# A change to a kernel

A Trainium2 kernel in raw Bass. Each change is traced through the code before it is run; then its result is given, and at the end why.

## The inputs

From the reference program:

~~~python
kernel_name = 'mk_lm_tower_d2_tok_ids2048_r4_48239a'
~~~

The reference program's inputs, by name, type and shape:

~~~text
x: int32 [8, 256]
L0_tok_Wq: float32 [4, 512, 128]
L0_tok_Wk: float32 [4, 512, 128]
L0_attn_Wr: float32 [2048, 512]
L0_attn_Wk: float32 [2048, 512]
L0_attn_Wv: float32 [2048, 512]
L0_attn_Wo: float32 [512, 2048]
L0_attn_time_decay: float32 [16, 128]
L0_attn_time_first: float32 [16, 128]
L0_attn_time_mix_k: float32 [1, 1, 512]
L0_attn_time_mix_v: float32 [1, 1, 512]
L0_attn_time_mix_r: float32 [1, 1, 512]
L0_ffn_w1: float32 [2048, 512]
L0_ffn_b1: float32 [2048]
L0_ffn_w2: float32 [512, 2048]
L0_ffn_b2: float32 [512]
L1_attn_Wq: float32 [512, 2048]
L1_attn_Wk: float32 [512, 2048]
L1_attn_Wv: float32 [512, 2048]
L1_attn_Wo: float32 [2048, 512]
L1_ffn_lut: float32 [16]
L1_ffn_gate_idx: int32 [1376, 512]
L1_ffn_up_idx: int32 [1376, 512]
L1_ffn_down_idx: int32 [512, 1376]
~~~

## The kernel

This version passes the check below. Parts that the changes do not touch are left out, as marked.

~~~python
from contextlib import ExitStack
import concourse.bass as bass
from concourse import mybir
ALU = mybir.AluOpType
ACT = mybir.ActivationFunctionType
AX = mybir.AxisListType
F32 = mybir.dt.float32
F16 = mybir.dt.float16
BF16 = mybir.dt.bfloat16
I32 = mybir.dt.int32
I16 = mybir.dt.int16
P = 128
B, S, D = 8, 256, 512
KT = D // P
NTOK = B * S
NT = NTOK // P
CH = 512
NC = NTOK // CH
TPC = CH // P
LAYERS = 4
HEADS = 16
FF = 2048
GLU = 1376
PW = 2048
EPS = 1e-5
SCALE = float(P) ** -0.5
RG = 2
R_GROUPS = HEADS // RG
F_GROUPS = FF // (4 * P)
M_GROUPS = HEADS // 4
# ... lines 31 to 34 left out
G_COLS = sum(2 * a + b for a, b in zip(G_WIDTH, D_WIDTH))
WORK = 7430
DEC = 264
DEC_BLOCKS = G_COLS // DEC
DEC_PER_PAIR = DEC_BLOCKS // (R_GROUPS // 2)
# ... lines 40 to 50 left out
def build(nc, a):
    with ExitStack() as ctx:
# ... lines 53 to 57 left out
        planes = sb("planes", [P, 6, KT * NTOK], F16)
# ... lines 59 to 65 left out
        wdec = sb("wdec", [P, HEADS], F32)
        wtmp = sb("wtmp", [P, HEADS], F32)
        cur = sb("cur", [P, 2, 8], F32)
        lutx = sb("lutx", [P, 8], I32)
        stat = sb("stat", [P, TPC, 6], F32)
        mv = sb("mv", [P, NT, 2], F32)
        rstd = sb("rstd", [P, NT], F32)
        half = sb("half", [P, TPC], F32)
# ... lines 74 to 79 left out
        ps = ctx.enter_context(nc.psum_tensor("ps", [P, 8, 512], F32))
        dec_dram = a["glu_dec"]
        def w32(at, n):
            return work[:, at:at + n]
        def w16(at, n):
            return work[:, at:at + n // 2].bitcast(F16)
        def act_T(plane):
            return planes[:, plane, :].rearrange("p (k t) -> p k t", k=KT)
        tokT = [act_T(0), act_T(1)]
        def encR(half_, tt):
            at = (tt % TPC) * NTOK + (tt // TPC) * CH
            return planes[:, 2 + half_, at:at + D]
        setup32 = planes[:, 4:6, :].rearrange("p a b -> p (a b)").bitcast(F32)
        qs = [w16(i * 256, CH) for i in range(2)]
        ks = [w16(512 + i * 256, CH) for i in range(2)]
        prob = w32(1024, 768)
        pT = [w16(1792 + i * 384, 768) for i in range(2)]
# ... lines 97 to 103 left out
        dec_chain = sem("dec_chain")
# ... lines 105 to 108 left out
        to_ps, to_hi, to_free = sem("to_ps"), sem("to_hi"), sem("to_free")
        tow_done = sem("tow_done")
        ln_stat, ln_rstd, ln_x_ready, ln_T, ln_hi, ln_done = (sem(x) for x in ("ln_stat", "ln_rstd", "ln_x_ready", "ln_T", "ln_hi", "ln_done"))
        mix_tmp, mix_y, mix_hi, mix_lo, mix_lo_v = (sem(x) for x in ("mix_tmp", "mix_y", "mix_hi", "mix_lo", "mix_lo_v"))
        r_ps, k2_ps, v_ps = sem("r_ps"), sem("k2_ps"), sem("v_ps")
        r_sb, k_sb, kv_sb, scan_done, s_sb, o32_sb, o_hi, o_lo = (sem(x) for x in ("r_sb", "k_sb", "kv_sb", "scan_done", "s_sb", "o32_sb", "o_hi", "o_lo"))
        wo_ps, wo_acc = sem("wo_ps"), sem("wo_acc")
        idx_in, dec_out = sem("idx_in"), sem("dec_out")
# ... lines 117 to 122 left out
        te, ve, se, ge = nc.tensor, nc.vector, nc.scalar, nc.gpsimd
# ... lines 124 to 126 left out
        def weight_slot(stage, g):
# ... lines 128 to 131 left out
            b_slot = planes[:, 2:4, :].rearrange("p a b -> p (a b)")
            return b_slot if g % 2 == 0 else wa[:, :]
        def halves(slot, piece, n=PW):
            at = piece * 2 * PW
            return [slot[:, at:at + n], slot[:, at + PW:at + PW + n]]
        def pe_project(u, bank, done, w, x, between=None):
# ... lines 138 to 158 left out
        def pe_transpose_probs(pe, u):
            pe.wait_ge(probs, u + 1)
            for b in range(2):
                for i in range(3):
                    at = b * 384 + i * P
                    mm = te.transpose(ps[:, 4 + b, i * P:i * P + P], prob[:, at:at + P], ident[:, :])
            mm.then_inc(pT_ps, 1)
        def act_q(act, u):
            act.wait_ge(q_ps, u + 1)
            se.activation(qs[0], ps[:, 0, :], ACT.Copy, scale=SCALE).then_inc(q_hi, 1)
        def act_k(act, u):
            act.wait_ge(k_ps, u + 1)
            se.activation(ks[0], ps[:, 1, :], ACT.Copy).then_inc(k_hi, 1)
# ... lines 172 to 181 left out
        def act_exp(act, u):
            act.wait_ge(row_max, u + 1)
            for b in range(2):
                se.activation(prob[:, b * 384:b * 384 + P], ps[:, 2, b * P:b * P + P], ACT.Exp,
                              bias=nmax[:, b:b + 1], accum_out=rsum[:, b:b + 1])
                last = se.activation(prob[:, b * 384 + P:b * 384 + 384], ps[:, 3, b * S:b * S + S], ACT.Exp,
                                     bias=nmax[:, 2 + b:3 + b], accum_out=rsum[:, 2 + b:3 + b])
            last.then_inc(exps, 1)
        def dve_norm(dve, u):
# ... lines 191 to 193 left out
            for b in range(2):
# ... lines 195 to 197 left out
                last = ve.tensor_scalar(x, x, rinv[:, 2 + b:3 + b], None, ALU.mult)
            last.then_inc(probs, 1)
        pT_view = ps[:, 4:6, 0:384]
        def act_pT(act, u):
            act.wait_ge(pT_ps, u + 1)
            se.activation(pT[0].rearrange("p (b k) -> p b k", b=2), pT_view, ACT.Copy).then_inc(pT_hi, 1)
# ... lines 204 to 207 left out
        def tok_project(pe, l, u, c, q, bank, done, between=None):
# ... lines 209 to 213 left out
            def w(i, kt):
                at = base + i * 4096 + q * 512 + kt * P
                if isinstance(l, int):
                    return wa[:, at + l * 1024:at + l * 1024 + P]
                return wa[:, bass.ds(l * 1024 + at, P)]
            pe_project(u, bank, done, w, lambda j, kt: tokT[j][:, kt, c * CH:c * CH + CH], between)
        TOK_OUT = [("T", i) for i in range(KT)] + [("R", i) for i in (1, 0, 3, 2)]
        TOK_BANK = [0, 1, 6, 7] * 2
        def tok_out_mm(pe, u, c, last_layer):
            pe.wait_ge(pT_split, u + 1)
            pe.wait_ge(enc_lo_rows, 4 * (c + 1))
            outs = TOK_OUT[4:] if last_layer else TOK_OUT
            for n, (kind, i) in enumerate(outs):
                bank = TOK_BANK[n]
                pe.wait_ge(to_free, (96 + 4 * c + n + 1) if last_layer else u * 8 + n + 1)
                if kind == "T":
                    for b in range(2):
                        k0 = c * TPC + 2 * b
# ... lines 232 to 237 left out
                else:
                    b, late = i // 2, i % 2
                    k0 = c * TPC + 2 * b
                    terms = [(k0, P if late else 0)] + ([(k0 + 1, S)] if late else [])
                    for z, (kk, at) in enumerate(terms):
                        for m, (x, y) in enumerate(PASSES):
                            mm = te.matmul(ps[:, bank, :], pT[y][:, b * 384 + at:b * 384 + at + P], encR(x, kk),
                                           start=(z == 0 and m == 0), stop=(z == len(terms) - 1 and m == 2))
                mm.then_inc(to_ps, 1)
        def tok_dst(c, n, half_):
            kind, i = TOK_OUT[n]
            if kind == "T":
                return tokT[half_][:, i, c * CH:c * CH + CH]
            return encR(half_, c * TPC + i)
        def ln_x(e):
            if e < 32:
                x = planes[:, 4 + e % 4 // 2, :].bitcast(F32).rearrange("p (k t) -> p k t", k=KT)
                at = ((NC - 1) * CH if e < 16 else 0) // 2
                return x[:, 2 * (e % 2):2 * (e % 2) + 2, at:at + CH // 2]
# ... lines 257 to 259 left out
        def ln_dve_chunk(dve, f, c, chain):
            for j in range(TPC):
                ins = ve.bn_stats(stat[:, j, :], h[:, c * TPC + j, :])
            chain(ins)
            for j in range(TPC):
                ins = ve.bn_aggr(mv[:, c * TPC + j, :], stat[:, j, :])
            chain(ins)
            ve.tensor_scalar(rstd[:, c * TPC:c * TPC + TPC], mv[:, c * TPC:c * TPC + TPC, 1], EPS, None, ALU.add).then_inc(ln_stat, 1)
        def ln_pool_chunk(pool, f, c):
            pool.wait_ge(ln_stat, 4 * f + c + 1)
            r = rstd[:, c * TPC:c * TPC + TPC]
            ge.tensor_tensor(r, r, half[:, :], ALU.pow).then_inc(ln_rstd, 1)
        def ln_dve_x(dve, f, c, j):
            e = 16 * f + 4 * c + j
            tt = c * TPC + j
            if j == 0:
                dve.wait_ge(ln_rstd, 4 * f + c + 1)
            if e >= 4:
                dve.wait_ge(ln_T, e - 3)
            ve.tensor_scalar(ln_x(e), h[:, tt, :].rearrange("p (k t) -> p k t", k=2), mv[:, tt, 0:1], rstd[:, tt:tt + 1], ALU.subtract,
                             ALU.mult).then_inc(ln_x_ready, 1)
        def ln_pe(pe, f, c, j):
# ... lines 282 to 287 left out
            mm.then_inc(ln_T, 1)
        def ln_act(act, f, c, j):
            e = 16 * f + 4 * c + j
            tt = c * TPC + j
            act.wait_ge(ln_T, e + 1)
            src = ln_bank(e).rearrange("p (k t) -> p k t", k=KT)
            se.activation(tokT[0][:, :, tt * P:tt * P + P], src, ACT.Copy).then_inc(ln_hi, 1)
        def ln_dve_lo(dve, f, c, j):
            e = 16 * f + 4 * c + j
            tt = c * TPC + j
# ... lines 298 to 301 left out
        def ln_chunk(eng, part, f, c):
            for j in range(TPC):
                part(eng, f, c, j)
        def last_pair(eng, p, pairs):
            return eng.If(p > pairs - 2)
        def first_pair(eng, p):
            return eng.If(p < 1)
        O_RW, O_FF, O_GL = 0, 4 * NC * R_GROUPS, 4 * NC * (R_GROUPS + F_GROUPS)
# ... lines 310 to 320 left out
        mix_out = [w32(at, 512) for at in (2560, 3072, 6664)]
# ... lines 322 to 325 left out
        oT = [[[w16(2564 + ((par_ * 2 + m) * 2 + i) * 256, 512) for i in range(2)] for m in range(RG)] for par_ in range(2)]
# ... lines 327 to 331 left out
        def rw_w(slot, what, i, kt, m):
            at = (what % 2) * 1024 + kt * RG * P + m * P
            return halves(slot, what // 2)[i][:, at:at + P]
        def rw_wo(slot, i, m):
            at = 1024 + m * D
            return halves(slot, 1)[i][:, at:at + D]
# ... lines 338 to 341 left out
        RW_PAIRS, FF_PAIRS, MO_PAIRS = R_GROUPS // 2, F_GROUPS // 2, M_GROUPS // 2
        def at_most(value, most):
            if isinstance(value, int):
                return value
            return nc.s_assert_within(value, 0, most, skip_runtime_bounds_check_because="the last pair skips the branch")
        class Maybe:
            def __init__(self, eng, cond):
                self.eng, self.cond = eng, cond
            def __enter__(self):
                self.inner = None
                if self.cond is not None:
                    self.inner = self.eng.If(self.cond)
# ... lines 354 to 357 left out
        def rw_pe_proj(pe, p, s, m):
# ... lines 359 to 363 left out
            if not (isinstance(p, int) and s == 0):
                pe.wait_ge(r_sb, n - 1)
                pe.wait_ge(k_sb, n - 1)
                pe.wait_ge(kv_sb, n - 1)
            for what, done in ((0, r_ps), (1, k2_ps), (2, v_ps)):
                for kt in range(KT):
                    for z, (i, j) in enumerate(PASSES):
                        mm = te.matmul(ps[:, 3 * m + what, :], rw_w(slot, what, i, kt, m),
                                       mix[what][j][:, kt, c * CH:c * CH + CH], start=(kt == 0 and z == 0),
# ... lines 373 to 380 left out
        def rw_act(act, p, s):
            for m in range(RG):
# ... lines 383 to 387 left out
                se.activation(r_buf, ps[:, 3 * m, :], ACT.Sigmoid).then_inc(r_sb, 1)
                act.wait_ge(k2_ps, n + 1)
                if not first:
                    act.wait_ge(kv_sb, n)
                se.activation(k_buf, ps[:, 3 * m + 1, :], ACT.Copy).then_inc(k_sb, 1)
# ... lines 393 to 395 left out
                se.activation(oT[s % 2][m][0], o_buf, ACT.Copy).then_inc(o_hi, 1)
        def rw_dve(dve, p, s, m):
            g = s // 4
            if s % 4 == 0 and m == 0:
                col = at_most(p * 4 + 2 * g, HEADS - 2)
# ... lines 401 to 404 left out
            dve.wait_ge(k_sb, n + 1)
            dve.wait_ge(v_ps, n + 1)
            ve.tensor_tensor(kv_buf[:, :, 1:257], k_buf.rearrange("p (b t) -> p b t", b=2),
                             ps[:, 3 * m + 2, :].rearrange("p (b t) -> p b t", b=2), ALU.mult).then_inc(kv_sb, 1)
            dve.wait_ge(kv_sb, n + 1)
# ... lines 410 to 419 left out
        def rw_dve_acc(dve, p, s, m):
            for j in (2 * m, 2 * m + 1):
                accumulate(dve, O_RW + p * 32 + 4 * s + j, 6 + j % 2, (s % 4) * TPC + j)
        def dec_block(dve, p, i):
            k = [0]
            def done(ins, apart=False):
                k[0] += 1
                ins.then_inc(dec_chain, 1)
                value = p * (DEC_PER_PAIR * DEC_OPS) + i * DEC_OPS + k[0] + 1
                if apart:
                    wait_apart(dve, dec_chain, value)
                else:
                    dve.wait_ge(dec_chain, value)
            lut = par[:, C_LUT:C_LUT + 16].bitcast(I32)
            def leaf(j):
                return ve.tensor_scalar(dec_v[:, j, :].bitcast(I32), dec_idx, lutx[:, j:j + 1], lut[:, 2 * j:2 * j + 1],
                                        ALU.bitwise_and, ALU.bitwise_xor)
            dve.wait_ge(dec_chain, p * (DEC_PER_PAIR * DEC_OPS) + i * DEC_OPS + 1)
            dve.wait_ge(idx_in, p * (16 * DEC_PER_PAIR) + 16 * (i + 1))
            done(ve.tensor_copy(dec_m[2], dec_idx))
            ve.tensor_scalar(dec_m[0], dec_m[2], 2, None, ALU.bitwise_and)
            ve.tensor_scalar(dec_m[1], dec_m[2], 4, None, ALU.bitwise_and)
            done(ve.tensor_scalar(dec_idx, dec_idx, 31, 31, ALU.logical_shift_left, ALU.arith_shift_right))
            ve.tensor_scalar(dec_m[2], dec_m[2], 8, None, ALU.bitwise_and)
            for j in range(1, 8):
                leaf(j)
            dve.wait_ge(dec_out, p * (16 * DEC_PER_PAIR) + 16 * (i + 1))
            done(leaf(0), apart=True)
            for b, n in ((0, 4), (1, 2), (2, 1)):
                pairs = dec_v[:, 0:8:8 // (2 * n), :].rearrange("p (n two) c -> p n two c", two=2)
                mask = dec_m[b].rearrange("p (n c) -> p n c", n=1).to_broadcast([P, n, DEC])
                ins = ve.copy_predicated(pairs[:, :, 0, :], mask, pairs[:, :, 1, :])
                if n > 1:
                    done(ins, apart=True)
            k[0] += 1
            assert k[0] == DEC_OPS
            ins.then_inc(dec_chain, 1)
        DEC_OPS = 6
        def rw_pool(pool, p, s):
            for m in range(RG):
                n = p * 16 + 2 * s + m
                pool.wait_ge(s_sb, n + 1)
                pool.wait_ge(r_sb, n + 1)
                ge.tensor_tensor(o_buf, o_buf, r_buf, ALU.mult).then_inc(o32_sb, 1)
                pool.wait_ge(o_hi, n + 1)
                ge.tensor_tensor(oT[s % 2][m][1], o_buf, oT[s % 2][m][0], ALU.subtract).then_inc(o_lo, 1)
        def split(pool, k, before, dst, nth, n=PW):
            wait_apart(pool, stg_full[k], 16 + before * 16)
            ge.tensor_scalar(dst[0], stg[:, k, 0:n], 1.0, 0.0, ALU.mult, ALU.add).then_inc(pool_chain, 1)
# ... lines 469 to 475 stand in the diff
            slot = weight_slot("ffn", g)
            if c == 0:
                pe.wait_ge(w_ready, p * 4 + WR_FF + 2 * g + 2)
            for m in range(4):
                n = p * 32 + 4 * s + m
                if not (isinstance(p, int) and s == 0):
                    pe.wait_ge(g32, n - 3)
                for kt in range(KT):
                    at = kt * CH + m * P
                    for x in range(2):
                        mm = te.matmul(ps[:, m, :], slot[:, at:at + P], tokT[x][:, kt, c * CH:c * CH + CH],
                                       start=(kt == 0 and x == 0), stop=(kt == KT - 1 and x == 1))
                mm.then_inc(h_ps, 1)
        def ff_pe_out(pe, p, s):
            slot = weight_slot("ffn", s // 4)
            pe.wait_ge(g_lo, p * 32 + 4 * s + 4)
            for j in range(TPC):
                out_tile(pe, O_FF + p * 32 + 4 * s + j, 6 + j % 2,
                         [(gT[s % 2][m][x][:, j * P:j * P + P], slot[:, PW + m * D:PW + m * D + D]) for m in range(4) for x in range(2)])
        def ff_act(act, p, s):
            g = s // 4
            if s % 4 == 0:
                act.wait_ge(par_cur, 2 * RW_PAIRS + p * 2 + g + 1)
            for m in range(4):
                n = p * 32 + 4 * s + m
                first = isinstance(p, int) and s == 0
                act.wait_ge(h_ps, n + 1)
                if not (first and m < 2):
                    act.wait_ge(g_lo, n - 1)
                se.activation(f32_buf[m % 2], ps[:, m, :], ACT.Gelu, bias=cur[:, g, m:m + 1]).then_inc(g32, 1)
                act.wait_ge(g32, n + 1)
                if m == 0 and not (isinstance(p, int) and s < 1):
                    act.wait_ge(wo_ps, O_FF + p * 32 + 4 * s)
                se.activation(gT[s % 2][m][0], f32_buf[m % 2], ACT.Copy).then_inc(g_hi, 1)
        def ff_dve(dve, p, s):
# ... lines 511 to 515 left out
            for m in range(4):
                n = p * 32 + 4 * s + m
                dve.wait_ge(g_hi, n + 1)
                ve.tensor_tensor(gT[s % 2][m][1], f32_buf[m % 2], gT[s % 2][m][0], ALU.subtract).then_inc(g_lo, 1)
        def ff_dve_acc(dve, p, s):
            for j in range(TPC):
                accumulate(dve, O_FF + p * 32 + 4 * s + j, 6 + j % 2, (s % 4) * TPC + j)
# ... lines 523 to 532 left out
        MU = LAYERS * NC
        vT = [[planes[:, 4, (q * 2 + i) * 2048:(q * 2 + i) * 2048 + 2048].rearrange("p (t d) -> p t d", t=TPC) for i in range(2)] for q in range(2)]
        oH = [[[planes[:, 5, ((q * 4 + j) * 2 + i) * 512:((q * 4 + j) * 2 + i) * 512 + 512] for i in range(2)] for j in range(4)] for q in range(2)]
# ... lines 536 to 538 left out
        def mo_q(pe, p, s, j, which, between=None):
# ... lines 540 to 542 left out
            pe_project(u, which, k_ps if which else q_ps,
                       lambda i, kt: halves(slot, which)[i][:, kt * CH + j * P:kt * CH + j * P + P],
                       lambda i, kt: tokT[i][:, kt, c * CH:c * CH + CH], between)
        def mo_v(pe, p, s, j):
# ... lines 547 to 553 left out
            tt = c * TPC + j
            for kt in range(KT):
                for z, (x, y) in enumerate(PASSES):
                    mm = te.matmul(ps[:, VB, :], tokT[x][:, kt, tt * P:tt * P + P], halves(slot, 2)[y][:, kt * CH:kt * CH + CH],
# ... lines 558 to 610 left out
        def mo_act_v(act, p, s, j):
            n = p * 32 + 4 * s + j
            act.wait_ge(mv_ps, n + 1)
            se.activation(vT[s % 2][0][:, j, :], ps[:, VB, :], ACT.Copy).then_inc(mv_hi, 1)
        def mo_act(act, p, s, j, nround, nstep, rcond, scond):
# ... lines 616 to 625 left out
            se.activation(oH[s % 2][j][0], ps[:, OB, :], ACT.Copy).then_inc(mo_hi, 1)
# ... lines 627 to 632 left out
        def mo_dve_acc(dve, p, s, tt):
            dve.wait_ge(mw_ps, p * 32 + 4 * s + tt + 5)
            x = h[:, ((s - 1) % 4) * TPC + tt, :]
# ... lines 636 to 654 left out
        GL_T = [(g, c) for g in range(3) for c in range(NC)]
# ... lines 656 to 658 left out
        hT = [[[w16(1024 + ((q * 4 + m) * 2 + i) * 256, 512) for i in range(2)] for m in range(4)] for q in range(2)]
        def gl_rows(g, m):
            return G_LAST if g == 2 and m == 2 else P
        def gl_pe_proj(pe, t):
# ... lines 663 to 666 left out
            for m in range(G_TILES[g]):
# ... lines 668 to 670 left out
                W = G_TILES[g] * P
                for piece, done in ((0, ga_ps), (1, up_ps)):
                    bank = 2 * (n % 2) + piece
                    for kt in range(KT):
                        for z, (i, j) in enumerate(PASSES):
                            at = kt * W + m * P
                            mm = te.matmul(ps[:, bank, :], halves(slot, piece)[i][:, at:at + P],
                                           tokT[j][:, kt, c * CH:c * CH + CH], start=(kt == 0 and z == 0),
                                           stop=(kt == KT - 1 and z == 2))
                    mm.then_inc(done, 1)
        def gl_pe_out(pe, t):
# ... lines 682 to 684 left out
            for j in range(TPC):
# ... lines 686 to 690 left out
        def gl_act(act, t):
            g, c = GL_T[t]
            for m in range(G_TILES[g]):
# ... lines 694 to 697 left out
                se.activation(sg_buf[n % 2], ps[:, 2 * (n % 2), :], ACT.Silu).then_inc(silu_sb, 1)
# ... lines 699 to 701 left out
                se.activation(hT[t % 2][m][0], sg_buf[n % 2], ACT.Copy).then_inc(gl_hi, 1)
# ... lines 703 to 711 left out
        def mix_act_copy(act, f, c, j):
            e = 16 * f + 4 * c + j
            act.wait_ge(ln_T, e + 1)
# ... lines 715 to 718 left out
            b, at = j // 2, 1 + (j % 2) * P
            src = ln_bank(e).rearrange("p (k t) -> p k t", k=KT)
            se.activation(xT32[:, :, b, at:at + P], src, ACT.Copy).then_inc(ln_done, 1)
# ... lines 722 to 735 left out
        def mix_dst(e, i):
            c, r = e // 12, e % 12
            return mix[r % 3][i][:, r // 3, c * CH:c * CH + CH]
# ... lines 739 to 757 left out
        def mix_act(act, c):
            for e, kt, w in mix_ops(c):
                act.wait_ge(mix_y, e + 1)
                se.activation(mix_dst(e, 0), mix_out[e % 3], ACT.Copy).then_inc(mix_hi, 1)
        TOK_HALF = 4
        def tok_pe(pe, l, c, nxt):
            u = l * 4 + c
            if nxt is not None:
                pe.wait_ge(to_free, 96 + 4 * c + 2 if isinstance(l, int) else u * 8 + 2)
                tok_project(pe, nxt[0], u + 1, nxt[1], 0, 0, q_ps)
                tok_project(pe, nxt[0], u + 1, nxt[1], 1, 1, k_ps)
            pe_transpose_probs(pe, u)
            if isinstance(l, int) and c > 0:
                ln_chunk(pe, ln_pe, 0, c - 1)
            if nxt is not None:
                pe_scores(pe, u + 1)
            if isinstance(l, int) and c > 0:
                pe.wait_ge(ln_done, 4 * c)
            tok_out_mm(pe, u, c, isinstance(l, int) and l == LAYERS - 1)
        def tok_act(act, l, c, nxt):
            u = l * 4 + c
            last = isinstance(l, int) and l == LAYERS - 1
            if nxt is not None:
                act_q(act, u + 1)
                act_k(act, u + 1)
            act_pT(act, u)
            if last and c > 0:
                ln_chunk(act, mix_act_copy, 0, c - 1)
            def out(n):
                act.wait_ge(to_ps, u * 8 + n + 1)
                se.activation(tok_dst(c, n, 0), ps[:, TOK_BANK[n], :], ACT.Copy).then_inc(to_hi, 1)
            if not last:
                out(0), out(1)
            if nxt is not None:
                act_exp(act, u + 1)
# ... lines 793 to 798 stand in the diff
                k = c
                act.wait_ge(stg_full[k], l * 16 + 16 * (P_ABS // 2 + 1))
                se.activation(stg[:, k, :], stg[:, k, :], ACT.Abs, accum_out=wabs(l, k)).then_inc(abs_done, 1)
        def wabs(l, k):
            return wsum[:, k * 4 + l:k * 4 + l + 1] if isinstance(l, int) else wsum[:, bass.ds(l + k * 4, 1)]
        def tok_dve(dve, l, c, nxt, chain):
            u = l * 4 + c
            last = isinstance(l, int) and l == LAYERS - 1
            if nxt is not None:
                dve_q(dve, u + 1)
                dve_k(dve, u + 1)
            if last and c > 0:
                ln_chunk(dve, ln_dve_x, 0, c - 1)
            dve_pT(dve, u)
            if nxt is not None:
                dve_max(dve, u + 1)
# ... lines 815 to 833 stand in the diff
                ln_dve_chunk(dve, 0, c, chain)
        def tower(eng, body, encode=None, before_last=None):
            with eng.Fori(0, LAYERS - 1) as l:
                for c in range(NC):
                    body(eng, l, c, (l, c + 1) if c < NC - 1 else (l + 1, 0))
                    if c == 0 and encode is not None:
                        with first_pair(eng, l):
                            encode(NC - 1)
            if before_last is not None:
                before_last()
            for c in range(NC):
                body(eng, LAYERS - 1, c, (LAYERS - 1, c + 1) if c < NC - 1 else None)
        def steps8(eng, pairs, own, nxt):
            with eng.Fori(0, pairs) as p:
                for s in range(8):
                    if s < 7:
                        nxt(eng, p, s + 1)
                    else:
                        with eng.If(p < pairs - 1):
                            nxt(eng, p + 1, 0)
                    own(eng, p, s)
        row = setup32[:, 0:D]
        peT = setup32[:, D:D + KT * S].rearrange("p (k t) -> p k t", k=KT)
        pe_rows = setup32[:, D + KT * S:D + KT * S + 2 * D].rearrange("p (a d) -> p a d", a=2)
        tok_cols = setup32[:, 2560:2560 + NTOK].bitcast(I32)
        tok_rows_i = setup32[:, 4608:4624].bitcast(I32)
        tok_rows = setup32[:, 4624:4640]
        ones = w32(7200, P)
        mask32 = work[:, 6000:6132]
        iota = work[:, 6128:6132]
        def enc_dst(e, half_):
            c, n = e // 8, e % 8
            return tokT[half_][:, n, c * CH:c * CH + CH] if n < 4 else encR(half_, c * TPC + n - 4)
        block = ctx.enter_context(nc.Block())
        @block.sync
        def _(sp):
            sp.dma_start(mask32, a["consts"][:, P:P + 132]).then_inc(consts_in, 16)
            sp.dma_start(setup32[:, 0:1536], a["consts"][:, K_ROW:K_ROW + 1536]).then_inc(consts_in, 16)
            sp.dma_start(tok_cols[:, 0:CH], a["tok_cols"][:, 0:CH]).then_inc(consts_in, 16)
# ... lines 873 to 877 left out
            sp.dma_start(tok_cols[:, CH:NTOK], a["tok_cols"][:, CH:NTOK]).then_inc(rest_in, 16)
# ... lines 879 to 884 left out
                    sp.wait_ge(w_ready, LAYERS - 1 + i)
                else:
                    sp.wait_ge(abs_done, i - 1)
                sp.dma_start(stg[:, i % 2, :], a["ff_w"][i]).then_inc(stg_full[i % 2], 16)
            for i in range(4):
                if i < 2:
                    sp.wait_ge(abs_done, 2 * F_GROUPS - 1 + i)
                else:
                    sp.wait_ge(w_ready, WR_RW + i - 1)
                sp.dma_start(stg[:, i % 2, :], a["rw_w"][i]).then_inc(stg_full[i % 2], 16)
            sp.wait_ge(mix_lo, 8 * NC)
            sp.wait_ge(mix_lo_v, 4 * NC)
            sp.dma_start(dec_idx, a["glu_idx"][:, 0:DEC]).then_inc(idx_in, 16)
            with sp.Fori(0, RW_PAIRS) as p:
                def rw_piece(k):
                    wait_apart(sp, w_ready, p * 4 + WR_RW + 4 + k - 1)
                    with last_pair(sp, p, RW_PAIRS):
                        sp.dma_start(stg[:, k % 2, :], a["ff_w"][k]).then_inc(stg_full[k % 2], 16)
                    with sp.If(p < RW_PAIRS - 1):
                        sp.dma_start(stg[:, k % 2, :], a["rw_w"][bass.ds(at_most(p * 4 + 4 + k, 2 * R_GROUPS - 1), 1)].rearrange("a p n -> (a p) n")).then_inc(stg_full[k % 2], 16)
                def dec_done(i, k):
                    wait_apart(sp, dec_chain, p * (DEC_PER_PAIR * DEC_OPS) + i * DEC_OPS + k + 1)
                def load_idx(pp, i):
                    sp.dma_start(dec_idx, a["glu_idx"][:, bass.ds(at_most(pp * (DEC_PER_PAIR * DEC) + i * DEC, G_COLS - DEC), DEC)]).then_inc(idx_in, 16)
                for i in range(DEC_PER_PAIR):
                    dec_done(i, 3)
                    if i < DEC_PER_PAIR - 1:
                        load_idx(p, i + 1)
                    else:
                        with sp.If(p < RW_PAIRS - 1):
                            load_idx(p + 1, 0)
                    dec_done(i, DEC_OPS)
# ... lines 917 to 923 stand in the diff
                    wait_apart(sp, w_ready, q * 2 + WR_FF + k - 1)
                    sp.dma_start(stg[:, k, :], a["ff_w"][bass.ds(q * 2 + k, 1)].rearrange("a p n -> (a p) n")).then_inc(stg_full[k], 16)
            with sp.Fori(0, 2 * M_GROUPS) as q:
                for k in range(2):
                    wait_apart(sp, w_ready, q * 2 + WR_MO + k - 1)
                    sp.dma_start(stg[:, k, :], a["mo_w"][bass.ds(q * 2 + k, 1)].rearrange("a p n -> (a p) n")).then_inc(stg_full[k], 16)
            sp.wait_ge(dec_out, 16 * DEC_BLOCKS + 16)
            at = 0
            for i in range(9):
                n = (G_WIDTH if i % 3 < 2 else D_WIDTH)[i // 3]
                sp.wait_ge(w_ready, WR_GL + i - 1)
                sp.dma_start(stg[:, i % 2, 0:n], dec_dram[:, at:at + n]).then_inc(stg_full[i % 2], 16)
                at += n
            for c in range(NC):
                sp.wait_ge(wo_acc, 2 + O_GL + 4 * (2 * NC + c) + 4)
                sp.dma_start(a["out"][:, c * TPC:c * TPC + TPC, :], h[:, c * TPC:c * TPC + TPC, :]).then_inc(out_sem, 16)
            sp.wait_ge(out_sem, 16 * NC)
        @block.gpsimd
        def _(pool):
            def tok_split(i):
                split(pool, i % 2, i // 2, [wa[:, 8192 + x * 4096 + i * 1024:8192 + x * 4096 + i * 1024 + 1024] for x in range(2)], i, 1024)
            def enc_low_rows(c):
                for n in range(TPC):
                    e = 8 * c + 4 + n
                    pool.wait_ge(enc_hi, e + 1)
                    ge.tensor_tensor(enc_dst(e, 1), tok_tmp[e % 4], enc_dst(e, 0), ALU.subtract).then_inc(enc_lo_rows, 1)
            tok_split(0), enc_low_rows(0), enc_low_rows(1), tok_split(1), tok_split(2)
            enc_low_rows(2), enc_low_rows(3), tok_split(3)
            def rw_split(g, pp, k):
                slot = weight_slot("rwkv", g)
                idx = pp * 4 + 2 * (g % 2) + k if not isinstance(pp, int) else 4 * pp + 2 * (g % 2) + k
                before = P_RW // 2 + pp * 2 + (g % 2) if isinstance(pp, int) else pp * 2 + (P_RW // 2 + g % 2)
                split(pool, k, before, halves(slot, k), WR_RW + idx if isinstance(pp, int) else idx + WR_RW)
            for c in range(NC):
# ... lines 958 to 967 left out
            with pool.Fori(0, RW_PAIRS) as p:
                for s in range(8):
                    rw_pool(pool, p, s)
                    if s >= 5:
                        with last_pair(pool, p, RW_PAIRS):
                            ln_pool_chunk(pool, 1, s - 5)
                    if s in (1, 2):
                        with pool.If(p > 0):
                            pool.wait_ge(wo_ps, p * 32 + 4)
                            rw_split(1, p, s - 1)
                    if s in (5, 6):
                        with pool.If(p < RW_PAIRS - 1):
                            pool.wait_ge(wo_ps, p * 32 + 20)
                            rw_split(0, p + 1, s - 5)
                        with last_pair(pool, p, RW_PAIRS):
# ... lines 983 to 987 left out
            ln_pool_chunk(pool, 1, NC - 1)
# ... lines 989 to 992 left out
            for c in range(NC):
# ... lines 994 to 1005 left out
            for c in range(NC):
# ... lines 1007 to 1011 left out
        def _(act):
            def encode(c):
                for e in range(8 * c, 8 * c + 8):
                    act.wait_ge(enc32, e + 1)
                    se.activation(enc_dst(e, 0), tok_tmp[e % 4], ACT.Copy).then_inc(enc_hi, 1)
# ... lines 1017 to 1022 left out
            ln_chunk(act, mix_act_copy, 0, NC - 1)
            mix_act(act, NC - 1)
            se.activation(wtmp[:, :], par[:, C_DECAY:C_DECAY + HEADS], ACT.Exp).then_inc(act_chain, 1)
            act.wait_ge(act_chain, 1)
            se.activation(wdec[:, :], wtmp[:, :], ACT.Exp, scale=-1.0).then_inc(act_chain, 1)
            rw_act(act, 0, 0)
            with act.Fori(0, RW_PAIRS) as p:
                for s in range(8):
                    if s < 7:
                        rw_act(act, p, s + 1)
                    else:
                        with act.If(p < RW_PAIRS - 1):
# ... lines 1035 to 1038 left out
            with act.Fori(0, FF_PAIRS) as p:
                for s in range(8):
                    if s < 7:
                        ff_act(act, p, s + 1)
                        if s < 2:
                            with first_pair(act, p):
                                ln_chunk(act, ln_act, 1, s + 2)
                    else:
                        with act.If(p < FF_PAIRS - 1):
                            ff_act(act, p + 1, 0)
            ln_chunk(act, ln_act, 2, 0)
            for j in range(TPC):
# ... lines 1051 to 1059 left out
            for t in range(len(GL_T)):
                gl_act(act, t)
                if t < NC - 1:
                    ln_chunk(act, ln_act, 3, t + 1)
        @block.vector
        def _(dve):
# ... lines 1066 to 1070 left out
            ve.memset(ones, 1.0).then_inc(to_free, 4)
            ve.memset(wsum[:, :], 0.0).then_inc(wo_ps, 4)
            ve.memset(half[:, :], -0.5).then_inc(wo_acc, 2)
            ve.memset(rsum[:, :], 0.0).then_inc(dec_out, 16)
            ve.memset(stat[:, :, :], 0.0).then_inc(dec_chain, 1)
# ... lines 1076 to 1088 left out
            def encode(c):
                for e in range(8 * c, 8 * c + 8):
# ... lines 1091 to 1095 left out
                    if n < 4:
                        for b in range(2):
                            ins = ve.scalar_tensor_tensor(tok_tmp[e % 4][:, b * S:b * S + S], tok_cols[:, c * CH + b * S:c * CH + b * S + S],
                                                          iota[:, n:n + 1], peT[:, n, :], ALU.is_equal, ALU.add)
                    else:
                        tt = c * TPC + n - 4
# ... lines 1102 to 1104 left out
                    if 0 < n < 5:
                        enc_low(e - 1)
            dve.wait_ge(consts_in, 48)
            encode(0), encode(1)
            dve_q(dve, 0)
            dve_k(dve, 0)
            encode(2)
            dve_max(dve, 0)
            dve_norm(dve, 0)
            tower(dve, lambda *x: tok_dve(*x, chain), encode,
                  lambda: ve.memset(xT32[:, :, :, 0:1], 0.0).then_inc(setup_done, 1))
            ln_chunk(dve, ln_dve_x, 0, NC - 1)
            dve.wait_ge(wsum_ps, 1)
            chain(ve.tensor_reduce(wsc[:, 0:2], ps[:, 3, 0:8].rearrange("p (w g) -> p w g", w=2), AX.X, ALU.add))
            chain(ve.tensor_scalar(wsc[:, 2:4], wsc[:, 0:2], 1.0 / (FF * D), 1e-8, ALU.mult, ALU.max))
            ve.reciprocal(wsc[:, 4:6], wsc[:, 2:4]).then_inc(scale_done, 1)
            mix_dve(dve, NC - 1)
            for b in range(2):
                for x in (kv_buf, s_buf):
                    ins = ve.memset(x[:, b, 0:1], 0.0)
            dve.wait_ge(act_chain, 2)
            for m in range(RG):
                rw_dve(dve, 0, 0, m)
            with dve.Fori(0, RW_PAIRS) as p:
                for s in range(8):
                    for m in range(RG):
                        if s < 7:
                            rw_dve(dve, p, s + 1, m)
                        else:
                            with dve.If(p < RW_PAIRS - 1):
                                rw_dve(dve, p + 1, 0, m)
                            with last_pair(dve, p, RW_PAIRS):
# ... lines 1137 to 1142 stand in the diff
                                    ln_chunk(dve, ln_dve_lo, 1, 1)
                                    ln_chunk(dve, ln_dve_x, 1, 2)
# ... lines 1145 to 1155 stand in the diff
                    if s >= 4:
# ... lines 1157 to 1166 stand in the diff
                        ff_dve(dve, p, s + 1)
                        if s < 2:
                            with first_pair(dve, p):
                                ln_chunk(dve, ln_dve_lo, 1, s + 2)
                                if s == 0:
                                    ln_chunk(dve, ln_dve_x, 1, 3)
                    else:
# ... lines 1174 to 1179 stand in the diff
                            dve.wait_ge(wo_acc, 2 + O_FF + 4 * (s + 1))
                            for tt in range((s - 4) * TPC, (s - 3) * TPC):
                                ins = ve.tensor_tensor(h[:, tt, :], h[:, tt, :], b2row, ALU.add)
                            ins.then_inc(b2_added, 1)
                            dve.wait_ge(b2_added, s - 3)
                        with last_pair(dve, p, FF_PAIRS):
                            dve.wait_ge(wo_acc, 2 + O_GL - 12 + 4 * (s - 4))
                            ln_dve_chunk(dve, 2, s - 4, chain)
            def mo_dve_round(p, s, j, *rest):
                mo_dve(dve, p, s, j, *rest)
                if s >= 5 and j == 3:
                    with last_pair(dve, p, MO_PAIRS):
                        dve.wait_ge(mw_acc, 8 + 52 + 4 * (s - 5))
                        ln_dve_chunk(dve, 3, s - 5, chain)
            ln_chunk(dve, ln_dve_x, 2, 0)
            ln_chunk(dve, ln_dve_lo, 2, 0)
            ln_chunk(dve, ln_dve_x, 2, 1)
            for j in range(TPC):
                mo_dve_v(dve, 0, 0, j)
            ln_chunk(dve, ln_dve_lo, 2, 1)
            ln_chunk(dve, ln_dve_x, 2, 2)
            dve_q(dve, MU)
            dve_k(dve, MU)
            ln_chunk(dve, ln_dve_lo, 2, 2)
            ln_chunk(dve, ln_dve_x, 2, 3)
            ln_chunk(dve, ln_dve_lo, 2, 3)
            dve_max(dve, MU)
            dve_norm(dve, MU)
            mo_rounds(dve, mo_dve_round)
            ln_chunk(dve, ln_dve_x, 3, 0)
            for tt in range(TPC):
# ... lines 1211 to 1214 left out
            ln_chunk(dve, ln_dve_x, 3, 1)
            for t in range(len(GL_T)):
                gl_dve(dve, t)
                if t < NC - 1:
                    ln_chunk(dve, ln_dve_lo, 3, t + 1)
                if t < NC - 2:
                    ln_chunk(dve, ln_dve_x, 3, t + 2)
                if t > 0:
                    for j in range(TPC):
                        accumulate(dve, O_GL + 4 * (t - 1) + j, 6 + j % 2, GL_T[t - 1][1] * TPC + j)
            for j in range(TPC):
                accumulate(dve, O_GL + 44 + j, 6 + j % 2, 12 + j)
        @block.tensor
        def _(pe):
            tok_project(pe, 0, 0, 0, 0, 0, q_ps)
            tok_project(pe, 0, 0, 0, 1, 1, k_ps)
            pe_scores(pe, 0)
            tower(pe, tok_pe)
            pe.wait_ge(abs_done, 2 * F_GROUPS)
            te.matmul(ps[:, 3, 0:8], ones, wsum[:, :], start=True, stop=True).then_inc(wsum_ps, 1)
            ln_chunk(pe, ln_pe, 0, NC - 1)
            pe.wait_ge(scale_done, 1)
            pe.wait_ge(mix_lo, 8)
            pe.wait_ge(mix_lo_v, 4)
            rw_pe_proj(pe, 0, 0, 0), rw_pe_proj(pe, 0, 0, 1)
            pe.wait_ge(mix_lo, 8 * NC)
            pe.wait_ge(mix_lo_v, 4 * NC)
            with pe.Fori(0, RW_PAIRS) as p:
                for s in range(8):
                    for m in range(RG):
                        if s < 7:
                            rw_pe_proj(pe, p, s + 1, m)
                        else:
# ... lines 1248 to 1253 stand in the diff
                                    ff_pe_proj(pe, 0, 0)
                        rw_pe_out(pe, p, s, m)
            def ff_pe_next(pe, p, s):
                if 1 <= s < NC:
                    with first_pair(pe, p):
                        pe.wait_ge(ln_done, 16 + 4 * (s + 1))
                ff_pe_proj(pe, p, s)
                if 1 <= s < NC - 1:
                    with first_pair(pe, p):
                        ln_chunk(pe, ln_pe, 1, s + 1)
            steps8(pe, FF_PAIRS, ff_pe_out, ff_pe_next)
            ln_chunk(pe, ln_pe, 2, 0)
            pe.wait_ge(ln_done, 36)
            for j in range(TPC):
                mo_v(pe, 0, 0, j)
            ln_chunk(pe, ln_pe, 2, 1)
            mo_q(pe, 0, 0, 0, 0)
            mo_q(pe, 0, 0, 0, 1)
            ln_chunk(pe, ln_pe, 2, 2)
            ln_chunk(pe, ln_pe, 2, 3)
            pe.wait_ge(ln_done, 48)
            pe_scores(pe, MU)
            mo_rounds(pe, lambda *x: mo_pe(pe, *x))
            for tt in range(TPC):
                mo_out(pe, MO_PAIRS, 0, tt, weight_slot("moba", 1))
            ln_chunk(pe, ln_pe, 3, 0)
            pe.wait_ge(ln_done, 52)
            gl_pe_proj(pe, 0)
            ln_chunk(pe, ln_pe, 3, 1)
            for t in range(len(GL_T)):
                if t < len(GL_T) - 1:
                    if t + 1 < NC:
                        pe.wait_ge(ln_done, 48 + 4 * (t + 2))
                    gl_pe_proj(pe, t + 1)
                if t + 2 < NC:
                    ln_chunk(pe, ln_pe, 3, t + 2)
                gl_pe_out(pe, t)
def kernel(**inputs):
# ... lines 1292 to 1295 left out
    W = {k: np.asarray(v) for k, v in inputs.items()}
# ... lines 1297 to 1312 left out
    ff_w = np.stack([q for g in range(F_GROUPS) for q in (
        flat(rows(w1[:, g * CH:g * CH + CH], CH)), flat(rows(w2[g * CH:g * CH + CH], D)))])
    mq, mk, mvv, mo = (W["L1_attn_" + n] for n in ("Wq", "Wk", "Wv", "Wo"))
    mo_w = np.stack([q for g in range(M_GROUPS) for q in (
        *(flat(rows(w[:, g * CH:g * CH + CH], CH)) for w in (mq, mk, mvv)), flat(rows(mo[g * CH:g * CH + CH], D)))])
# ... lines 1318 to 1320 left out
    parts, at = [], 0
    for t in G_TILES:
        parts += [rows(gi[:, at:at + t * P], t * P), rows(ui[:, at:at + t * P], t * P), rows(di[at:at + t * P], D)]
        at += t * P
# ... lines 1325 to 1341 left out
    arrays = {
        "tok_cols": np.broadcast_to(x.reshape(1, NTOK), (P, NTOK)), "tok_rows": x.reshape(NT, P).T, "consts": consts, "par": par,
# ... lines 1344 to 1354 left out
~~~

## The check

Each version is built for the chip and then run in the instruction-level simulator with its race detector on. The run must end, and the outputs must be finite and agree with the reference within bounds. A version can fail by a data race, a semaphore race, a deadlock, NaN or inf, wrong values, a read of memory that it has not written, or a refusal by the build. The simulator fills memory that was never written with NaN and refuses most reads of bytes that still belong to an earlier tile. The race detector takes semaphore waits and drains, with what follows from them, as order. Queue order serves between TensorE's matmuls and transposes, except in the row-tile case below; on another engine it does not order a compute instruction's write after an earlier compute instruction's read, whatever the distance. It also counts as data races, when nothing orders them, two engines on one PSUM bank and 32-partition quadrant, reads included; two matmuls from different row tiles of one tiling mode into one bank and quadrant; and two Pool instructions in which different Q7 cores both read or both write the same 16 partitions, the cores being counted from each operand's start partition. A wait on an engine's compute instruction covers its earlier compute instructions. Most reads of SBUF or PSUM bytes last written under another tensor's name are refused, padding included.

## Change 1, to the kernel above

~~~diff
--- before.py
+++ after.py
@@ -469,7 +469,12 @@
             pool.wait_ge(pool_chain, nth + 1)
             ge.tensor_tensor(dst[1], stg[:, k, 0:n], dst[0], ALU.subtract).then_inc(w_ready, 1)
         f32_buf = [w32(i * 512, 512) for i in range(2)]
-        gT = [[[w16(1024 + ((q * 4 + m) * 2 + i) * 256, 512) for i in range(2)] for m in range(4)] for q in range(2)]
+        def ff_g(q, m, i):
+            if q == 0:
+                return w16(1024 + (m * 2 + i) * 256, 512)
+            at = (m * 2 + i) // 3 * NTOK + (1 + (m * 2 + i) % 3) * CH
+            return planes[:, 5, at:at + CH]
+        gT = [[[ff_g(q, m, i) for i in range(2)] for m in range(4)] for q in range(2)]
         magic = 1.5 * 2.0 ** 23
         def ff_pe_proj(pe, p, s):
             g, c = s // 4, s % 4
@@ -793,6 +798,11 @@
             if not last:
                 for n in range(2, 8):
                     out(n)
+            else:
+                for n in range(4):
+                    i = TOK_OUT[4 + n][1]
+                    act.wait_ge(to_ps, 96 + 4 * c + n + 1)
+                    se.activation(h[:, c * TPC + i, :], ps[:, TOK_BANK[n], :], ACT.Copy).then_inc(to_free, 1)
             if last and c > 0:
                 mix_act(act, c - 1)
             if c < 2:
@@ -815,19 +825,14 @@
             if last and c > 0:
                 mix_dve(dve, c - 1)
             def out(n):
-                if last:
-                    i = TOK_OUT[4 + n][1]
-                    dve.wait_ge(to_ps, 96 + 4 * c + n + 1)
-                    ve.tensor_copy(h[:, c * TPC + i, :], ps[:, TOK_BANK[n], :]).then_inc(to_free, 1)
-                else:
+                if not last:
                     dve.wait_ge(to_hi, u * 8 + n + 1)
                     ve.tensor_tensor(tok_dst(c, n, 1), ps[:, TOK_BANK[n], :], tok_dst(c, n, 0), ALU.subtract).then_inc(to_free, 1)
-            n_out = 4 if last else 8
-            for n in range(n_out // 2):
+            for n in range(4):
                 out(n)
             if nxt is not None:
                 dve_norm(dve, u + 1)
-            for n in range(n_out // 2, n_out):
+            for n in range(4, 8):
                 out(n)
             if last:
                 dve.wait_ge(to_free, 4 + 96 + 4 * (c + 1))
@@ -917,7 +922,7 @@
                     sp.dma_start(dec_dram[:, bass.ds(p * (DEC_PER_PAIR * DEC) + i * DEC, DEC)], dec_v[:, 0, :]).then_inc(dec_out, 16)
                     if i in (3, 5, 11, 13):
                         rw_piece((3, 5, 11, 13).index(i))
-            sp.wait_ge(ln_T, 32)
+            sp.wait_ge(dec_chain, DEC_BLOCKS * DEC_OPS + 1)
             sp.dma_start(b2row, a["b2"]).then_inc(b2_in, 16)
             with sp.Fori(2, F_GROUPS) as q:
                 for k in range(2):
@@ -1137,6 +1142,7 @@
                                 if m == 0:
                                     ln_chunk(dve, ln_dve_lo, 1, 0)
                                     ln_chunk(dve, ln_dve_x, 1, 1)
+                                    dec_block(dve, RW_PAIRS - 1, 13)
                                 else:
                                     dve.wait_ge(o_lo, 8 * NC * RG)
                                     ff_dve(dve, 0, 0)
@@ -1145,11 +1151,14 @@
                         if m == 0:
                             if s < 7:
                                 rw_dve_acc(dve, p, s, 0)
+                                if s == 6:
+                                    with last_pair(dve, p, RW_PAIRS):
+                                        ln_chunk(dve, ln_dve_x, 1, 0)
+                                dec_block(dve, p, 2 * s)
                             else:
                                 with dve.If(p < RW_PAIRS - 1):
                                     rw_dve_acc(dve, p, s, 0)
-                            dec_block(dve, p, 2 * s)
-                            if s == 7:
+                                    dec_block(dve, p, 2 * s)
                                 with last_pair(dve, p, RW_PAIRS):
                                     rw_dve_acc(dve, p, s, 0)
                     rw_dve_acc(dve, p, s, 1)
@@ -1157,10 +1166,11 @@
                         with last_pair(dve, p, RW_PAIRS):
                             dve.wait_ge(wo_acc, 2 + O_FF - 12 + 4 * (s - 4))
                             ln_dve_chunk(dve, 1, s - 4, chain)
-                            if s == 6:
-                                ln_chunk(dve, ln_dve_x, 1, 0)
-                    dec_block(dve, p, 2 * s + 1)
-            dve.wait_ge(dec_out, 16 * DEC_BLOCKS + 16)
+                    if s < 6:
+                        dec_block(dve, p, 2 * s + 1)
+                    else:
+                        with dve.If(p < RW_PAIRS - 1):
+                            dec_block(dve, p, 2 * s + 1)
             with dve.Fori(0, FF_PAIRS) as p:
                 for s in range(8):
                     if s < 7:
@@ -1174,6 +1184,9 @@
                         with dve.If(p < FF_PAIRS - 1):
                             ff_dve(dve, p + 1, 0)
                     ff_dve_acc(dve, p, s)
+                    if s in (2, 3):
+                        with first_pair(dve, p):
+                            dec_block(dve, RW_PAIRS - 1, 12 + s)
                     if s >= 4:
                         with first_pair(dve, p):
                             dve.wait_ge(b2_in, 16)
@@ -1248,6 +1261,10 @@
                             with pe.If(p < RW_PAIRS - 1):
                                 rw_pe_proj(pe, p + 1, 0, m)
                             with last_pair(pe, p, RW_PAIRS):
+                                if m == 0:
+                                    pe.wait_ge(r_sb, NC * HEADS)
+                                    pe.wait_ge(k_sb, NC * HEADS)
+                                    pe.wait_ge(kv_sb, NC * HEADS)
                                 ln_chunk(pe, ln_pe, 1, m)
                                 if m == 0:
                                     pe.wait_ge(ln_done, 20)
~~~

### Trace

1. Hunks in diff order.
- `ff_g`: `gT[0]` stays at `work` 1024..3071; `gT[1]` moves to plane 5 of `planes`.
- `tok_act`: in the last layer ACT copies banks 0, 1, 6, 7 into `h` and increments `to_free`.
- `tok_dve`: DVE loses those copies; non-last layers keep outs 0..3 and 4..7.
- sync: the `b2row` DMA waits for `dec_chain` instead of `ln_T` 32.
- DVE RWKV loop: `dec_block` 13 of the last pair moves to s=7, 14 and 15 to the FFN loop; `ln_dve_x(1,0)` moves earlier in s=6; the final `dec_out` wait is dropped.
- FFN loop: `dec_block(3, 12 + s)` at s=2, 3 of the first pair.
- PE: waits on `r_sb`, `k_sb`, `kv_sb` at 64 before `ln_pe(1,0)`.

2. `gT[1]` addresses. Index m*2+i runs 0..7, giving `at` = 512, 1024, 1536, 2560, 3072, 3584, 4608, 5120, each 512 long. The end is 5632 of 8192. `ln_x` for e=16..31 has `at` = 0 over fp32 rows of 1024, so it touches fp16 columns 0..511 of each 2048 block. The two sets are disjoint.

3. Does an old reader of plane 5 remain when `gT[1]` is first written? ACT writes `gT[1][0][0]` in `ff_act(0,1)` after `h_ps` 5. PE issued `ff_pe_proj(0,1)` after every `rw_pe_proj`. The Trainium skill's TensorE page says matmuls complete in program order, so any projection reading plane 5 is finished. DVE writes the low half after `g_hi`. PE reads both after `g_lo`. At the other end, `oH` is written by ACT after PE work that follows `ff_pe_out` of s=7, which waited for `g_lo`. Closed.

4. `to_free` now has two incrementing engines. It starts at 4, and DVE adds 96 in layers 0..2, giving 100. Can ACT's increments meet the last-layer waits 97..100 in place of DVE's? ACT's first one follows `to_ps` 97. PE increments that after `pe.wait_ge(pT_split, u + 1)` with u=12. `dve_pT(12)` is behind all outs of u=11 on DVE, and a wait on it covers them. So the count is 100 before ACT adds anything. For c=1 PE waits 102, meaning ACT copies n=0, 1 of banks 0, 1; then 101..104 bank by bank. The last value is 116, which DVE awaits for c=3 as `4 + 96 + 4 * (c + 1)`. No semaphore race.

5. Bank and `h` ordering. `ln_pe(0,c-1)` may reuse any of the banks that ACT copied: it needs x from DVE, whose statistics waited for all four ACT copies of c-1. DVE reads `h` only after `to_free`. Any early alias of `h` used in encoding is ordered through PE's `enc_lo_rows` and `pT_split` waits. The ACT copy is fp32 from PSUM to SBUF, a legal form.

6. Deadlock in the last tower layer? ACT for c: q, k, pT, mix copy c-1, `act_exp`, the four copies, then `mix_act(c-1)`. DVE: q, k, x, pT, max, `mix_dve(c-1)`, norm, wait. If `mix_dve` waits for `mix_hi`, ACT must first pass the copies. These need `to_ps`, hence PE's `pT_split` and `ln_done` 4c, both produced before those points; `act_exp` needs `row_max`, which precedes `mix_dve`. No cycle.

7. Decode block count. `R_GROUPS` is 8, so there are 4 pairs of 16 blocks. For p<3: s=0..5 runs 2s and 2s+1, s=6 runs 12 and 13, s=7 runs 14 and 15. For p=3: 0..12 in order, 13 inside s=7 m=0 only, then 14 and 15 at FFN s=2, 3 under `first_pair`. Each block adds 6, ending at 1 + 384 = 385, exactly sync's `DEC_BLOCKS * DEC_OPS + 1`. An integer p=3 gives bases 288, 768 and 768, the same as the loop values. Order and counts hold.

8. Can sync stall the later blocks? Index 13 is loaded after `dec_done(12, 3)`, itself after `rw_piece(2)` at i=11, which needs the first FFN split at Pool s=5. Index 14 is loaded after `dec_done(13, 3)`, before `rw_piece(3)`. `ff_w` pieces 0..3 (groups 0, 1) go out by i=13, so PE can run FFN s=4..7. Blocks 14 and 15 need no group 2 weights. `b2row` is loaded after block 15 at s=3; DVE first waits for `b2_in` at s=4. `ff_w` from q=2 follows and serves p=1. No cycle.

9. `ln_dve_x(1,0)` at s=6 m=0, before `rw_dve(7,1)`. It waits for `ln_rstd` 5, from Pool s=5 after `rw_pool(5)`; `ln_stat` 5 came at DVE s=4. The `ln_T` waits are 13..16, all from f=0. Its target columns are chunk 0 of planes 4, 5; chunk 0 was last projected at s=4, and DVE has already waited for `v_ps` of s=7 m=0. `h` chunk 0 was finished at s=4. Closed.

10. The earlier x could let `ln_pe(1,0)` overwrite banks still being read for n=63. PE now waits for 64 = `NC * HEADS` on each semaphore, and n runs 0..63. Each 64 comes from `rw_act(3,7)` and `rw_dve(3,7,1)`, issued in iteration s=6 and needing no PE work after `proj(7,1)`. DVE ahead of it needs block 12, whose index is loaded before `rw_piece(2)`. The wait is met and the banks are guarded.

11. Are the decode buffers free in the FFN? Their declarations are left out. Visible spans: `oT` fills 2564..4611; FFN now uses 0..1023 and 1024..3071. Since `dec_block` ran beside `oT` and `oT` writes were live, the buffers avoid 2564..4611; the RWKV buffers are live too. With `gT[1]` gone from 3072..5119, the visible FFN accesses meet `dec_*` only if those lie inside 0..2563. The printed `oT` base of 2564 equals three 512 and two 514 word buffers, r, k, o, kv and s, which supports decode space above 4612.

12. The dropped `dec_out` wait. Block 15's store reads `dec_v[:, 0, :]` and may be in flight when sync issues `b2row`; `dec_chain` 385 covers DVE only. The Trainium skill's DMA page says two DMAs on one queue are unordered; the question is an overlap of `b2row` with `dec_v[:, 0, :]`. The former `gT` ended at 5120, so `b2row` lies outside 1024..5119. A `dec_v` starting at 4612 would put its row 0 at 4612..4875, clear of it. The declarations are left out, so this stays an open possibility without a visible overlap. The GLU part is safe: sync waits for `dec_out` before loading its weights, and `hT` writes follow from them.

13. Weighing. Counts, banks, plane 5 columns and waits all close. The riskiest new access is ACT's copy into `h` with `to_free`, closed by `pe.wait_ge(pT_split, u + 1)` and DVE's 116 wait. The residual risk is block 15's store against `b2row` or later scratch in the same words, a possible B. The forecast is a pass.

Verdict before the run: it passes the check (chance of passing: 77 in 100).

### Result

The version passed the check.

## Why change 1 passed

A near version failed with a data race:

~~~text
PsumBankConflict: PSUM bank conflict (core 0): Activation READ(ps) and the earlier PE WRITE(ps) both use PSUM bank 4, partitions 0-31, and nothing orders them: the earlier instruction is PE instruction #4717 and engine Activation is only synchronized with PE instructions through #4689.
Prior Instruction I-9283 :  PE Matmult out=[dt.float32@ps_set+2432:[[4096, 128], [1, 128]]] in=[dt.float32@ident_set:[[128, 128], [1, 128]], dt.float32@planes_set+17536:[[24576, 128], [1, 128]]] start_tensor_calc=True stop_tensor_calc=True is_transpose=True tile_size=(128, 128) tile_position=(0, 0)  update:S[ln_T]++1
[cut]
~~~

From that version to this one:

~~~diff
--- before.py
+++ after.py
@@ -1262,4 +1262,8 @@
                                 rw_pe_proj(pe, p + 1, 0, m)
                             with last_pair(pe, p, RW_PAIRS):
+                                if m == 0:
+                                    pe.wait_ge(r_sb, NC * HEADS)
+                                    pe.wait_ge(k_sb, NC * HEADS)
+                                    pe.wait_ge(kv_sb, NC * HEADS)
                                 ln_chunk(pe, ln_pe, 1, m)
                                 if m == 0:
~~~

The place most easily broken is the move of `ln_chunk(dve, ln_dve_x, 1, 0)`. Before the change it ran after both `rw_dve(dve, p, s + 1, m)` calls of s=6. The x tiles that start `ln_pe` therefore came behind DVE's wait `dve.wait_ge(k_sb, n + 1)` with n=63, and DVE order implied that ACT had drained the last k bank. Now x is issued in the m=0 half, ahead of `rw_dve` for m=1, so x no longer implies `k_sb` 64.

PE restores the order with `pe.wait_ge(k_sb, NC * HEADS)`, 4 * 16 = 64, beside the same waits on `r_sb` and `kv_sb`. Without these lines the near version failed: a PE transpose wrote bank 4 (`ps_set+2432` is 4 * 512 + 384) and a later Activation read of bank 4 was unordered against it. The read is likely `se.activation(k_buf, ps[:, 3 * m + 1, :], ACT.Copy)` with m=1; the message does not print it.

The deciding rule, stated by the check, the message and the Trainium skill's PSUM page, is that two engines on one bank and quadrant need an order. The waits cannot deadlock: `rw_act` and `rw_dve` for s=7 are issued in iteration s=6, and the PE work they need is issued before these waits.

The trace in hindsight. The forecast was right. Step 10 decided it: it named the overwrite of banks still being read for n=63 and closed it with the waits for 64. It did not spell out that `dve.wait_ge(k_sb, n + 1)`, ahead of the old x, had given this order. 

Steps 11 and 12 rested on left-out buffer declarations: the decode space above 4612 and the place of `b2row` were inferred. Step 2 covered `ln_x` only for e=16..31, since the lines for later e are left out. The pass settles for the simulator the doubt of step 12, block 15's store against `b2row`, and the decode buffers of step 11. It shows nothing about the chip.

To carry over. When a producer is moved ahead of its own engine's wait for another engine, list what its consumer inherited through that wait. Here, PE's reuse of a PSUM bank needed waits that cover the readers of that bank once x moved before the last `rw_dve`.
